# A change to a kernel

A Trainium2 kernel in raw Bass for eight cores. Each change is traced through the code before it is run; then its result is given, and at the end why.

## The inputs

From the reference program:

~~~python
kernel_name = 'mk_seq_postln_d1_jaxref_r8_698a29'
_drawn_inputs = setup_inputs
def setup_inputs(seed: int=0):
    np.random.seed(seed)
    _w = jnp.asarray
    def _L0_attn_setup():
        import jax, jax.numpy as jnp
        import numpy as np
        B, L = (4, 256)
        D_MODEL, D_INNER, D_STATE, DT_RANK, D_CONV = (128, 256, 16, 64, 4)
        key = jax.random.key(seed)
        ks = jax.random.split(key, 10)
        s = lambda k, shape, sc: jax.random.normal(k, shape, dtype=jnp.float32) * sc
        return {'x': s(ks[0], (B, L, D_MODEL), 1.0), 'W_in': s(ks[1], (2 * D_INNER, D_MODEL), D_MODEL ** (-0.5)), 'conv_w': s(ks[2], (D_INNER, D_CONV), D_CONV ** (-0.5)), 'conv_b': s(ks[3], (D_INNER,), 0.02), 'A_log': jnp.log(jnp.arange(1, D_STATE + 1, dtype=jnp.float32)), 'D': jnp.ones((D_INNER,), dtype=jnp.float32), 'W_x': s(ks[4], (DT_RANK + 2 * D_STATE, D_INNER), D_INNER ** (-0.5)), 'W_dt': s(ks[5], (D_INNER, DT_RANK), DT_RANK ** (-0.5)), 'b_dt': s(ks[6], (D_INNER,), 0.02) - 4.0, 'W_out': s(ks[7], (D_MODEL, D_INNER), D_INNER ** (-0.5))}
    _L0_attn_in = _L0_attn_setup()
    def _L0_ffn_setup():
        import jax, jax.numpy as jnp
        import numpy as np
        E = 8
        K = 2
        D = 128
        P = 512
        key = jax.random.key(seed)
        ks = jax.random.split(key, 8)
        s = lambda fan_in: 1.0 / np.sqrt(fan_in)
        x = jax.random.normal(ks[0], (2, 256, D), dtype=jnp.float32)
        W1 = jax.random.normal(ks[1], (E, D, P), dtype=jnp.float32) * s(D)
        b1 = jax.random.normal(ks[2], (E, P), dtype=jnp.float32) * 0.01
        W2 = jax.random.normal(ks[3], (E, P, D), dtype=jnp.float32) * s(P)
        b2 = jax.random.normal(ks[4], (E, D), dtype=jnp.float32) * 0.01
        Wr = jax.random.normal(ks[5], (D, E), dtype=jnp.float32) * s(D)
        br = jax.random.normal(ks[6], (E,), dtype=jnp.float32) * 0.01
        return {'x': x, 'W1': W1, 'b1': b1, 'W2': W2, 'b2': b2, 'Wr': Wr, 'br': br}
    _L0_ffn_in = _L0_ffn_setup()
    _d = {'L0_attn_x': _L0_attn_in['x'], 'L0_attn_W_in': _L0_attn_in['W_in'], 'L0_attn_conv_w': _L0_attn_in['conv_w'], 'L0_attn_conv_b': _L0_attn_in['conv_b'], 'L0_attn_A_log': _L0_attn_in['A_log'], 'L0_attn_D': _L0_attn_in['D'], 'L0_attn_W_x': _L0_attn_in['W_x'], 'L0_attn_W_dt': _L0_attn_in['W_dt'], 'L0_attn_b_dt': _L0_attn_in['b_dt'], 'L0_attn_W_out': _L0_attn_in['W_out'], 'L0_ffn_W1': _L0_ffn_in['W1'], 'L0_ffn_b1': _L0_ffn_in['b1'], 'L0_ffn_W2': _L0_ffn_in['W2'], 'L0_ffn_b2': _L0_ffn_in['b2'], 'L0_ffn_Wr': _L0_ffn_in['Wr'], 'L0_ffn_br': _L0_ffn_in['br']}
    _x0 = _d['L0_attn_x']
    _d['L0_attn_x'] = jax.random.normal(jax.random.fold_in(jax.random.key(seed), 1), (4, 1024, 128), dtype=_x0.dtype)
    del _x0
    return _d
def setup_inputs(seed=0):
    import zlib
    import numpy as np
    out = dict(_drawn_inputs(seed))
    spreads = {'L0_attn_D': (1.0, 0.2)}
    factors = {'L0_attn_b_dt': 64.0,
     'L0_ffn_b1': 8.0,
     'L0_ffn_b2': 8.0,
     'L0_attn_W_x': 8.0,
     'L0_attn_W_dt': 8.0,
     'L0_attn_A_log': 8.0}
    for name, (base, spread) in spreads.items():
        noise = np.random.default_rng([zlib.crc32(name.encode()), seed]).standard_normal(out[name].shape)
        drawn = base * np.exp(spread * noise) if base else spread * noise
        out[name] = jnp.asarray(drawn.astype(out[name].dtype))
    for name, factor in factors.items():
        out[name] = (out[name] * factor).astype(out[name].dtype)
    return out
~~~

## The kernel

This version passes the check below. Parts that the changes do not touch are left out, as marked.

~~~python
from contextlib import ExitStack
import numpy as np
import concourse.bass as bass
from concourse import mybir
F32 = mybir.dt.float32
F32R = mybir.dt.float32r
U8 = mybir.dt.uint8
ALU = mybir.AluOpType
ACT = mybir.ActivationFunctionType
AX_X = mybir.AxisListType.X
CORES = 8
P = 128
EPS = 1e-5
# ... lines 14 to 27 stand in the diff
    TC = HALF // CHUNKS
    NT = TC // P
    TAPS = 4
    assert DM == P and DH == 2 and RK == 64 and NS == 16 and NE == 8 and NC == 4 and HALF == 512 and TILES == 4
    widths = [("conv_w", DH * TAPS), ("conv_b", DH), ("d", DH), ("b1", NE * NC), ("b2", NE), ("wr", NE), ("br", NE),
              ("alog", NS), ("flag", 1)]
    at, col = {}, 0
    for name, width in widths:
        at[name] = slice(col, col + width)
        col += width
    NV = col
    NP = NS // 2
    PAIRS = CHUNKS * NP
    EF_RING, ABAR_RING, RING = 7, 6, 2
# ... lines 42 to 46 left out
    PAIR = 2 * DH * ROW
# ... lines 48 to 54 left out
    def sb(name, shape, dt=F32, scope=ctx):
        return scope.enter_context(nc.sbuf_tensor(name, shape, dt))
    def ps(name, shape):
        return ctx.enter_context(nc.psum_tensor(name, shape, F32))
    def sem(name):
        return ctx.enter_context(nc.semaphore(name))
    with ctx:
        mats = sb("mats", [P, 2 * DH + 2, P])
        wx, wout, ident, later_t = mats[:, 0:DH], mats[:, DH:2 * DH], mats[:, 2 * DH], mats[:, 2 * DH + 1]
        ones = sb("ones", [P, P])
        select = sb("select", [P, 2 * NS], F32R)
        w_in = sb("w_in", [P, 2 * DI])
        wdt = sb("wdt", [RK + 1, DI])
        vec = sb("vec", [P, NV])
        conv_w = vec[:, at["conv_w"]].rearrange("p (h k) -> p h k", h=DH)
        conv_b, d_skip, b1, b2, wr, br, alog, flag = (
            vec[:, at[n]] for n in ("conv_b", "d", "b1", "b2", "wr", "br", "alog", "flag"))
        a_exp, a_neg = sb("a_exp", [P, NS]), sb("a_neg", [P, NS])
        wr_hi, wr_lo = sb("wr_hi", [P, NE], F32R), sb("wr_lo", [P, NE], F32R)
        w1_hi, w1_lo = sb("w1_hi", [P, NE, PF], F32R), sb("w1_lo", [P, NE, PF], F32R)
        not_first = sb("not_first", [P, NT, NE])
# ... lines 76 to 81 stand in the diff
        b_warm = sb("b_warm", [P, TILES, NS, 2])
        u_w, u_m, dt_m = sb("u_w", [P, TILES, DI]), sb("u_m", [P, DH, HALF]), sb("dt_m", [P, DH, HALF])
        drive = [sb(f"drive{i}", [P, PAIR]) for i in range(RING)]
        h = [sb(f"h{i}", [P, PAIR]) for i in range(RING)]
        hc = [sb(f"hc{i}", [P, 2, DH, TC]) for i in range(RING)]
        carry = sb("carry", [P, NS, DH])
        acc = [sb(f"acc{c}", [P, 2, DH, TC]) for c in range(CHUNKS)]
        gated_y, skip = sb("gated_y", [P, DH, TC]), sb("skip", [P, DH, HALF])
        x1 = sb("x1", [P, TILES, DM])
# ... lines 91 to 103 left out
        w2 = sb("w2", [P, NE, NC, DM], scope=before_ctx)
# ... lines 105 to 108 left out
        w2_lo = sb("w2_lo", [P, NE, NC, DM], F32R)
# ... lines 110 to 112 left out
        ef = [e[:, 0:TILES * DI].rearrange("p (c d) -> p c d", c=TILES) for e in ef_room]
        w1_raw = hidden[:].rearrange("p a b -> p (a b)").rearrange("p (e f) -> p e f", e=NE)
        weight_flat = weight[:].rearrange("p e t -> p (e t)")
        xs_w = weight_flat[:, 0:DH * HALF].rearrange("p (h t) -> p h t", h=DH)
        dt_w = weight_flat[:, DH * HALF:2 * DH * HALF].rearrange("p (c d) -> p c d", c=TILES)
        abar_flat = abar[:].rearrange("p n r -> p (n r)")
# ... lines 119 to 126 stand in the diff
        b_copies = [weight_flat[:, i * 2 * TC:(i + 1) * 2 * TC] for i in range(len(POOL_DRIVES))]
        drive_rooms = [*drive, *ef_room[0:4]]
        DRIVE_ROOM = [n % RING for n in range(NP)] + [0, 1, 2, 3, 4, 5, 0, 1]
        drive_of = [drive_rooms[i][:] for i in DRIVE_ROOM]
        def unpadded(flat):
            return flat[:, 0:2 * DH * TC].rearrange("p (s h t) -> p s h t", s=2, h=DH)
# ... lines 133 to 137 left out
        dt_late = h[0][:, 0:DI]
        warmup = ef_room[0][:]
        LAST_IN_W2_ROOM = (10, 11, 12, 13)
        w2_hi = [w[:, 0:2 * PF].rearrange("p (e c d) -> p e c d", e=2, c=NC) for w in w2_hi_room[0:NE // 2]]
        hidden_hi = hidden_hi_room[:, 0:EXPERTS_HELD, 0:NC * TC].rearrange("p e (c t) -> p e c t", c=NC)
        hidden_of, hidden_lo = (ring[:].rearrange("p (e c) t -> p e c t", c=NC) for ring in (hidden, hidden_lo_ring))
        A, B, C = ps("A", [P, 1024]), ps("B", [P, 1024]), ps("C", [P, 1024])
# ... lines 145 to 151 stand in the diff
        b_rows, c_rows = (banks[0], banks[2]), (banks[1], banks[3])
        h0_bank = [banks[6 + i][:, DI:DI + 2 * DH].rearrange("p (h s) -> p s h", s=2) for i in range(2)]
        h0_rows_bank = [banks[6 + i][0:2, 0:DI] for i in range(2)]
        states_bank = banks[6]
        wide, y = banks[4:6], banks[6:8]
        y_of = [y[E % 2] for E in range(NE)] + [(banks[7], banks[1], banks[2], banks[6])[e % 4] for e in range(NE)]
        attn_bank = [(banks[7], banks[0])[c][:, 0:TC] for c in range(CHUNKS)]
        x1t_bank = [(banks[6], banks[1])[c][:, 0:TC] for c in range(CHUNKS)]
        score_bank = [(banks[7], banks[2])[c][:, 0:NT * NE] for c in range(CHUNKS)]
# ... lines 161 to 173 stand in the diff
        v_w_ready, v_m_ready, xst_ready = sem("v_w_ready"), sem("v_m_ready"), sem("xst_ready")
        abs_done, exp_done, ln_done, soft_step = (
            [sem(f"{n}_{side}") for side in ("w", "m")] for n in ("abs_done", "exp_done", "ln_done", "soft_step"))
        xst_copied, late_summed = sem("xst_copied"), sem("late_summed")
        dt_w_ready, dt_m_ready, u_w_ready, u_m_ready = sem("dt_w_ready"), sem("dt_m_ready"), sem("u_w_ready"), sem("u_m_ready")
        a_exp_ready, a_ready, later_ready = sem("a_exp_ready"), sem("a_ready"), sem("later_ready")
        e_ready, f_pool, f_dve, h0_ready = sem("e_ready"), sem("f_pool"), sem("f_dve"), sem("h0_ready")
        carry_ready, carried = sem("carry_ready"), sem("carried")
        abar_ready, b_ready, c_ready = sem("abar_ready"), sem("b_ready"), sem("c_ready")
        drive_dve, drive_pool, scan_done, hc_done = sem("drive_dve"), sem("drive_pool"), sem("scan_done"), sem("hc_done")
        heads_cleared, handed_on, hc_summed = sem("heads_cleared"), sem("handed_on"), sem("hc_summed")
        b_spread, b_copied = sem("b_spread"), sem("b_copied")
        acc_added = [sem(f"acc_added{c}") for c in range(CHUNKS)]
        h0_copied, b_warm_cleared = sem("h0_copied"), sem("b_warm_cleared")
        ef_read = sem("ef_read")
        dx_ready, skip_ready, sum_step, gated, attn_ready, res_done = (
            sem("dx_ready"), sem("skip_ready"), sem("sum_step"), sem("gated"), sem("attn_ready"), sem("res_done"))
        ln1_step, ln1_pow, ln1_done = sem("ln1_step"), sem("ln1_pow"), sem("ln1_done")
        ln2_step, ln2_pow, ln2_done = sem("ln2_step"), sem("ln2_pow"), sem("ln2_done")
        x1t_ready, x1t_hi_done, x1t_lo_done = sem("x1t_ready"), sem("x1t_hi_done"), sem("x1t_lo_done")
        score_ready, router_step, router_exp, route_turned, route_copied = (
            sem("score_ready"), sem("router_step"), sem("router_exp"), sem("route_turned"), sem("route_copied"))
        route_stored = sem("route_stored")
        weight_loaded = [sem(f"weight_loaded{i}") for i in range(4)]
        w1_hi_done, w1_split = sem("w1_hi_done"), sem("w1_split")
        w2_hi_done, w2_split = sem("w2_hi_done"), sem("w2_split")
        hidden_hi_act, hidden_hi_dve, hidden_lo_pool, hidden_lo_dve = (
            sem("hidden_hi_act"), sem("hidden_hi_dve"), sem("hidden_lo_pool"), sem("hidden_lo_dve"))
# ... lines 202 to 208 stand in the diff
        LO_ON_POOL = [(e, j) for e, j in HALVES if e < FFN_AHEAD and j == 0]
        LO_ON_DVE = [half for half in HALVES if half not in LO_ON_POOL]
        def half_of(ring, e, j):
            return ring[:, e % (EXPERTS_HELD), j * NC // 2:(j + 1) * NC // 2]
        def hidden_room_free(engine, e, j):
# ... lines 214 to 217 left out
        def hidden_rounded(engine, e, j):
            if (e, j) in HI_ON_ACT:
                engine.wait_ge(hidden_hi_act, HI_ON_ACT.index((e, j)) + 1)
            else:
                engine.wait_ge(hidden_hi_dve, HI_ON_DVE.index((e, j)) + 1)
# ... lines 223 to 243 left out
            return rows(pair)[:, :, :, 1:]
        def f_count(s):
            return 2 + sum(q not in F_ON_DVE for q in range(1, s + 1))
        def for_halves(bank):
            return bank.rearrange("p (s t) -> p s t", s=2).unsqueeze(2).to_broadcast([P, 2, DH, TC])
# ... lines 249 to 262 stand in the diff
                sp.wait_ge(route_stored, 16 * (c + 1))
                for k in range(4):
                    if c > 0:
                        sp.wait_ge(y_taken, NE * (c - 1) + 2 * k + 2)
                    else:
                        sp.wait_ge(drive_pool, len(POOL_DRIVES))
                    sp.dma_start(weight[:, 2 * k:2 * k + 2, :],
                                 route_dram[c, 2 * k:2 * k + 2].partition_broadcast(P)).then_inc(weight_loaded[k], 16)
                if c > 0:
                    sp.wait_ge(ln2_done, c)
                    sp.dma_start(out[(c - 1) * TC:c * TC].rearrange("(t p) c -> p t c", p=P),
                                 x1[:, tiles(c - 1), :]).then_inc(out_stored, 16)
            sp.wait_ge(ln2_done, CHUNKS)
            sp.dma_start(out[(CHUNKS - 1) * TC:].rearrange("(t p) c -> p t c", p=P),
                         x1[:, tiles(CHUNKS - 1), :]).then_inc(out_stored, 16)
            sp.wait_ge(out_stored, 16 * CHUNKS)
        @block.gpsimd
        def _(pool):
            pool.memset(not_first[:], 1.0).then_inc(pool_set, 1)
            pool.memset(minus_half[:], -0.5).then_inc(pool_set, 1)
            pool.memset(euler[:], float(np.e)).then_inc(pool_set, 1)
# ... lines 284 to 286 left out
            def rest_of_w1(k):
                two = slice(2 * k, 2 * k + 2)
                pool.wait_ge(w1_hi_done, k + 1)
                pool.tensor_tensor(w1_lo[:, two], w1_raw[:, two], w1_hi[:, two].bitcast(F32), ALU.subtract).then_inc(w1_split, 1)
# ... lines 291 to 301 left out
            for k, half in enumerate((late, early)):
                pool.wait_ge(xst_copied, 1)
                pool.wait_ge(dt_w_ready, k + 1)
                pool.tensor_tensor(u_w[:, half], dt_w[:, half], u_w[:, half], ALU.mult).then_inc(u_w_ready, 1)
            pool.wait_ge(u_w_ready, 2)
            for k, half in enumerate((late, early)):
                pool.wait_ge(e_ready, k + 1)
                pool.tensor_tensor(ef[0][:, half], ef[0][:, half], u_w[:, half], ALU.mult).then_inc(f_pool, 1)
            for s in range(1, NS):
                if s not in F_ON_DVE:
                    pool.wait_ge(e_ready, s + 2)
                    pool.tensor_tensor(ef[s % EF_RING][:], ef[s % EF_RING][:], u_w[:], ALU.mult).then_inc(f_pool, 1)
# ... lines 314 to 320 left out
            def gated_skip(c):
                pool.wait_ge(gate_ready, c + 1)
                pool.wait_ge(dx_ready, DH)
                pool.tensor_tensor(skip[:, :, tokens(c)], skip[:, :, tokens(c)], gate[:, :, tokens(c)],
                                   ALU.mult).then_inc(skip_ready, 1)
            def drive_in(n):
                i = POOL_DRIVES.index(n)
# ... lines 328 to 331 left out
                u = u_m[:, :, tokens(n // NP)].unsqueeze(1).to_broadcast([P, 2, DH, TC])
                pool.tensor_tensor(steps(drive_of[n]), u, for_halves(b_copies[i]), ALU.mult).then_inc(drive_pool, 1)
            def power(step, value, done, v, r):
                pool.wait_ge(step, value)
                pool.tensor_tensor(r[:], v[:], minus_half[:], ALU.pow).then_inc(done, 1)
# ... lines 337 to 344 left out
            def rest_of_w2(k):
                pool.wait_ge(w2_hi_done, k + 1)
                pool.wait_ge(y_ready, 2 * k + 2)
                pool.tensor_tensor(w2_lo[:, 2 * k:2 * k + 2], w2[:, 2 * k:2 * k + 2], w2_hi[k].bitcast(F32),
# ... lines 349 to 385 left out
            add_expert(1, 2)
            power(ln2_step, LN, ln2_pow, vareps2, rstd2)
            for e in range(3, NE - 2):
                add_expert(1, e)
            power(ln2_step, 2 * LN, ln2_pow, vareps2, rstd2)
# ... lines 391 to 415 stand in the diff
            def soft_exp(side, e, k):
                w = columns(1 - k)
                act.wait_ge(abs_done[side], k + 1)
                act.activation(e[:, w], e[:, w], ACT.Exp, scale=(1.0, -1.0)[side]).then_inc(exp_done[side], 1)
            def soft_ln(side, e, log, k):
                w = columns(1 - k)
                act.wait_ge(exp_done[side], k + 1)
# ... lines 423 to 442 stand in the diff
            act.wait_ge(xdbl_m_ready, 1)
            act.copy(dt_rank_m[0:RK, :], xdbl_bank[0:RK, :]).then_inc(main_copied, 1)
            soft_ln(0, e_w, l_w, 0)
            soft_ln(0, e_w, l_w, 1)
            act.copy(bc_parts[RK:P, :], xdbl_bank[RK:P, :]).then_inc(main_copied, 1)
            act.copy(bc_low, xdbl_bank[RK + 2 * NS:P, :]).then_inc(main_copied, 1)
# ... lines 449 to 451 left out
            for j in range(2):
                ins = act.copy(b_warm[:, :, j::2, j], bw_bank[:, :, j::2])
            ins.then_inc(warm_copied, 1)
            for k in range(2):
                act.wait_ge(v_m_ready, k + 1)
                act.activation(e_m[:, columns(1 - k)], vm_bank[1 - k], ACT.Abs).then_inc(abs_done[1], 1)
            for k in range(2):
# ... lines 459 to 464 stand in the diff
                act.activation(ef[s % EF_RING][:], later_bank, ACT.Exp, scale=a_neg[:, s:s + 1]).then_inc(e_ready, 1)
            def decay(c, s):
                n = c * NP + s // 2
                if n == 0:
                    act.wait_ge(dt_m_ready, 2)
# ... lines 470 to 475 left out
            def copy_h0_rows(k):
# ... lines 477 to 479 left out
                act.copy(h0_rows[k % 2], h0_rows_bank[k % 2]).then_inc(h0_copied, 1)
            def carry_out(k):
                act.wait_ge(scan_done, k + 1)
                act.copy(carry[:, 2 * k:2 * k + 2, :], rows(h[k % RING][:])[:, :, :, TC]).then_inc(carried, 1)
            act.wait_ge(a_ready, 1)
            for k, half in enumerate((slice(TILES // 2, TILES), slice(0, TILES // 2))):
                act.wait_ge(later_ready, k + 1)
                act.activation(ef[0][:, half], later_bank[:, half], ACT.Exp, scale=a_neg[:, 0:1]).then_inc(e_ready, 1)
# ... lines 488 to 490 left out
            for s in range(NS - AHEAD):
# ... lines 492 to 497 left out
                if s == 7:
                    round_w1(3)
            def hand_on(n):
# ... lines 501 to 503 left out
                act.copy(heads(drive_of[n]), carry[:, 2 * k:2 * k + 2, :]).then_inc(handed_on, 1)
            def copy_b(i):
                act.wait_ge(b_spread, i + 1)
                act.wait_ge(acc_added[0], max(n for n in range(NP) if HC_ROOM[n] in (2, 3)))
                act.copy(b_copies[i], wide[i % 2]).then_inc(b_copied, 1)
# ... lines 509 to 515 left out
            act.preload_act_table(ACT.Silu)
# ... lines 517 to 520 left out
            for c in range(CHUNKS):
                act.wait_ge(z_ready, c + 1)
                act.activation(gate[:, :, tokens(c)], z_bank[c].rearrange("p (h t) -> p h t", h=DH),
                               ACT.Silu).then_inc(gate_ready, 1)
# ... lines 525 to 536 left out
            def x1_hi(c):
# ... lines 538 to 540 left out
                act.copy(x1t_hi[:], x1t_bank[c]).then_inc(x1t_hi_done, 1)
            def rows_of_route(c):
# ... lines 543 to 545 left out
                act.copy(route_rows[:], route_bank[c]).then_inc(route_copied, 1)
            def round_w2(k):
                if k == 0:
                    act.wait_ge(w2_loaded, 16)
                act.wait_ge(scan_done, LAST_IN_W2_ROOM[k] + 1)
                act.copy(w2_hi[k], w2[:, 2 * k:2 * k + 2]).then_inc(w2_hi_done, 1)
            def gelus(c):
                for pair in range(NE * NC // 2):
# ... lines 554 to 563 left out
                    for j in range(2):
                        ins = act.activation(hidden[:, (2 * G + j) % HIDDEN, :], wide[G % 2][:, j * TC:(j + 1) * TC],
                                             ACT.Gelu_apprx_tanh, bias=b1[:, 2 * pair + j:2 * pair + j + 1])
                    ins.then_inc(gelu_done, 1)
                    e, j = divmod(pair, 2)
                    if c > 0 and j == 1 and (e, 0) in HI_ON_ACT:
                        act.wait_ge(gelu_done, G)
                        hidden_room_free(act, e, 0)
                        act.copy(half_of(hidden_hi, e, 0), half_of(hidden_of, e, 0)).then_inc(hidden_hi_act, 1)
# ... lines 573 to 577 left out
            gelus(0)
            x1_hi(1)
            gelus(1)
        @block.vector
        def _(dve):
            dve.memset(warmup, 0.0).then_inc(warmup_set, 1)
# ... lines 584 to 611 stand in the diff
            dve.wait_ge(mats_loaded, 16)
            dve.tensor_tensor(select[:], ident[:, RK:RK + 2 * NS], ident[:, RK + 2 * NS:P], ALU.add).then_inc(select_set, 1)
            for k in range(2):
                w = columns(1 - k)
                dve.wait_ge(v_w_ready, k + 1)
                dve.tensor_scalar(e_w[:, w], A[:, w], EXP_CAP, None, ALU.min).then_inc(abs_done[0], 1)
            def softplus(side, bank, e, log, poly, small, dt, done):
                def begin(k):
                    w = columns(1 - k)
                    dve.wait_ge(exp_done[side], k + 1)
                    dve.tensor_scalar(poly[:, w], e[:, w], -0.5, 1.0, ALU.mult, ALU.add).then_inc(soft_step[side], 1)
                    dve.tensor_scalar(small[:, w], e[:, w], LOG1P_SMALL, None, ALU.is_lt).then_inc(soft_step[side], 1)
                def square(k, stepped):
                    w = columns(1 - k)
                    dve.wait_ge(soft_step[side], stepped)
                    dve.tensor_tensor(poly[:, w], poly[:, w], e[:, w], ALU.mult).then_inc(soft_step[side], 1)
                def mend(k, stepped):
                    w = columns(1 - k)
                    dve.wait_ge(soft_step[side], stepped)
                    dve.wait_ge(ln_done[side], k + 1)
                    dve.copy_predicated(log[:, w], small[:, w], poly[:, w]).then_inc(soft_step[side], 1)
                def add(k, stepped):
                    w = columns(1 - k)
                    dve.wait_ge(soft_step[side], stepped)
                    if side == 0:
                        dve.tensor_tensor(dt[:, w], bank[:, w], log[:, w], ALU.max).then_inc(done, 1)
                    else:
                        dve.scalar_tensor_tensor(out=dt[:, w], in0=bank[:, w], scalar=0.0, in1=log[:, w], op0=ALU.max,
                                                 op1=ALU.add).then_inc(done, 1)
# ... lines 641 to 651 left out
            dve.tensor_scalar(a_neg[:], a_exp[:], -1.0, None, ALU.mult).then_inc(a_ready, 1)
# ... lines 653 to 655 left out
            dve.wait_ge(xs_ready, 2 * DH)
            dve.tensor_tensor(u_m[:], dt_m[:], xs_m[:], ALU.mult).then_inc(u_m_ready, 1)
            def carry_in(k):
# ... lines 659 to 661 left out
                dve.tensor_scalar(heads(drive_of[k]), h0_bank[k % 2], flag[:, 0:1], None, ALU.mult).then_inc(carry_ready, 1)
            def drive_in(n):
                if n == 0:
                    dve.wait_ge(u_m_ready, 1)
                i = DVE_DRIVES.index(n)
                dve.wait_ge(b_ready, i + 1)
                drive_room_free(dve, n)
                u = u_m[:, :, tokens(n // NP)].unsqueeze(1).to_broadcast([P, 2, DH, TC])
                dve.tensor_tensor(steps(drive_of[n]), u, for_halves(b_rows[i % 2]), ALU.mult).then_inc(drive_dve, 1)
            def scan(n):
                c, k = divmod(n, NP)
                if n in POOL_DRIVES:
                    dve.wait_ge(drive_pool, POOL_DRIVES.index(n) + 1)
                else:
                    dve.wait_ge(drive_dve, DVE_DRIVES.index(n) + 1)
# ... lines 677 to 688 left out
                dve.tensor_tensor_scan(h[n % RING][:], abar_of[n], drive_of[n], 0.0, ALU.mult, ALU.add).then_inc(scan_done, 1)
            def times_c(n):
# ... lines 691 to 698 left out
                elif before in PE_ADDS:
                    dve.wait_ge(hc_summed, PE_ADDS.index(before) + 1)
                else:
                    dve.wait_ge(acc_added[before // NP], max(before % NP, 1))
                dve.tensor_tensor(hc_of[n], steps(h[n % RING][:]), for_halves(c_rows[n % 2]), ALU.mult).then_inc(hc_done, 1)
# ... lines 704 to 714 left out
            def gate_y_first():
# ... lines 716 to 721 left out
                dve.tensor_tensor(gated_y[:], gated_y[:], gate[:, :, tokens(0)], ALU.mult).then_inc(gated, 1)
            def gate_y_end():
# ... lines 724 to 729 left out
                dve.tensor_tensor(gated_y[:], gated_y[:], gate[:, :, tokens(1)], ALU.mult).then_inc(gated, 1)
            def statistics(c, st, mv, ve, step):
                first = (2 * NT + 1) * c
                for i in range(NT):
                    dve.bn_stats(st[:, i, :], x1[:, c * NT + i, :]).then_inc(step, 1)
# ... lines 735 to 739 left out
            def normalise(c, powered, mv, r, done):
                dve.wait_ge(powered, c + 1)
                for i in range(NT):
                    ins = dve.tensor_scalar(x1[:, c * NT + i, :], x1[:, c * NT + i, :], mv[:, i, 0:1], r[:, i:i + 1],
                                            ALU.subtract, ALU.mult)
                ins.then_inc(done, 1)
            def residual(c):
                dve.wait_ge(attn_ready, c + 1)
                if c == 0:
                    dve.wait_ge(x_tok_loaded, 16)
                dve.tensor_tensor(x1[:, tiles(c), :], attn_bank[c].rearrange("p (t d) -> p t d", t=NT), x1[:, tiles(c), :],
# ... lines 751 to 755 left out
            def over_experts(column):
                return column.unsqueeze(2).to_broadcast([P, NT, NE])
            def router(c):
# ... lines 759 to 761 left out
                dve.tensor_tensor(score[:], score_bank[c].rearrange("p (t e) -> p t e", t=NT),
                                  br.unsqueeze(1).to_broadcast([P, NT, NE]), ALU.add).then_inc(router_step, 1)
# ... lines 764 to 776 left out
                dve.tensor_tensor_scan(rank[:].rearrange("p t e -> p (t e)"), not_first[:].rearrange("p t e -> p (t e)"),
                                       equal[:].rearrange("p t e -> p (t e)"), 0.0, ALU.mult,
# ... lines 779 to 781 left out
                dve.tensor_scalar(room[:], n_above[:], -1.0, 2.0, ALU.mult, ALU.add).then_inc(router_step, 1)
# ... lines 783 to 785 left out
                dve.tensor_tensor(rank[:], rank[:], equal[:], ALU.mult).then_inc(router_step, 1)
# ... lines 787 to 791 left out
                dve.tensor_tensor(emask[:], escore[:], chosen[:], ALU.mult).then_inc(router_step, 1)
# ... lines 793 to 799 left out
                dve.tensor_tensor(route[:], emask[:], over_experts(einv[:]), ALU.mult).then_inc(router_step, 1)
            def weigh(c, e):
# ... lines 802 to 808 left out
                dve.scalar_tensor_tensor(out=(weighted[e % 2] if e else total[c % 2])[:], in0=y_of[E][:, 0:TC],
                                         scalar=b2[:, e:e + 1], in1=weight[:, e, :], op0=ALU.add, op1=ALU.mult).then_inc(y_taken, 1)
# ... lines 811 to 821 left out
            def add_experts(c):
                dve.wait_ge(sum_ready, c + 1)
                dve.tensor_tensor(x1[:, tiles(c), :], sum_bank[c].rearrange("p (t d) -> p t d", t=NT), x1[:, tiles(c), :],
# ... lines 825 to 835 left out
            def decayed(s):
                dve.wait_ge(u_w_ready, 2)
                dve.wait_ge(e_ready, s + 2)
                dve.tensor_tensor(ef[s % EF_RING][:], ef[s % EF_RING][:], u_w[:], ALU.mult).then_inc(f_dve, 1)
# ... lines 840 to 910 left out
                if e == 2:
                    norm2_end(0)
            add_experts(1)
            statistics2(1)
            norm2_end(1)
# ... lines 916 to 938 stand in the diff
                ins = pe.matmul(xdbl_bank[0:RK, :], wx[:, i, 0:RK], xs_w[:, i, :], start=(i == 0), stop=(i == DH - 1))
            ins.then_inc(xdbl_w_ready, 1)
            for t in range(TILES):
                for i in range(DH):
                    ins = pe.transpose(xst_bank[:, t, i * P:(i + 1) * P], xs_w[:, i, t * P:(t + 1) * P], ident)
            ins.then_inc(xst_ready, 1)
            pe.wait_ge(warm_copied, 1)
            pe.wait_ge(dve_set, 1)
            pe.wait_ge(wdt_loaded, 16)
            for t in reversed(range(TILES)):
                ins = pe.matmul(vw_bank[:, t, :], dt_rank_w[:, t * P:(t + 1) * P], wdt[:], start=True, stop=True)
                if t % 2 == 0:
                    ins.then_inc(v_w_ready, 1)
            for i in range(DH):
# ... lines 953 to 959 stand in the diff
                                    stop=(i == DH - 1))
            ins.then_inc(b_warm_ready, 1)
            pe.wait_ge(main_copied, 1)
            for i in reversed(range(DH)):
                pe.matmul(vm_bank[i], wdt[:, i * P:(i + 1) * P], dt_rank_m[:], start=True, stop=True).then_inc(v_m_ready, 1)
# ... lines 965 to 970 left out
            pe.matmul(later_bank[:, 0:2, :], ones[:], dt_late.unsqueeze(1).to_broadcast([P, 2, DI]), start=True, stop=False)
# ... lines 972 to 976 left out
            for _ in range(3):
                pe.matmul(banks[7], ident, x_sb[:, 0:512], start=True, stop=True)
            def spread(bank, first, n, ready):
                c, k = divmod(n, NP)
                for j in range(2):
                    row = first + 2 * k + j
                    ins = pe.matmul(bank[:, j * TC:(j + 1) * TC], select[RK:P, row:row + 1].to_broadcast([RK, P]),
                                    bc_parts[RK:P, tokens(c)], start=True, stop=True)
                ins.then_inc(ready, 1)
            def rows_of_b(n):
# ... lines 987 to 992 left out
                if n in DVE_DRIVES:
                    i = DVE_DRIVES.index(n)
# ... lines 995 to 1007 left out
            def start_state(s, of_tiles=tuple(reversed(range(TILES)))):
                k = s // 2
                for t in of_tiles:
# ... lines 1011 to 1018 left out
                    elif s in F_ON_DVE:
                        pe.wait_ge(f_dve, F_ON_DVE.index(s) + 1)
# ... lines 1021 to 1044 left out
            def x1_turn(c):
                pe.wait_ge(ln1_done, c + 1)
                for t in range(NT):
                    ins = pe.transpose(x1t_bank[c][:, t * P:(t + 1) * P], x1[:, c * NT + t, :], ident)
# ... lines 1049 to 1079 left out
            def second_layer(c, e):
                E = NE * c + e
                if E == 0:
                    pe.wait_ge(w2_loaded, 16)
# ... lines 1084 to 1093 left out
                if c > 0:
                    pe.wait_ge(w2_split, e // 2 + 1)
                    for k in range(NC):
                        if k % 2 == 0:
                            half = e, k // 2
                            if half in LO_ON_POOL:
                                pe.wait_ge(hidden_lo_pool, LO_ON_POOL.index(half) + 1)
                            else:
                                pe.wait_ge(hidden_lo_dve, LO_ON_DVE.index(half) + 1)
# ... lines 1103 to 1106 left out
                for k in range(NC):
                    if k % 2 == 0:
                        pe.wait_ge(gelu_done, (NC * E + k) // 2 + 1)
                    ins = pe.matmul(y_of[E][:, 0:TC], w2[:, e, k, :], hidden[:, (NC * E + k) % HIDDEN, :], start=(k == 0),
# ... lines 1111 to 1127 left out
                for t in range(NT):
                    w = slice(t * P, (t + 1) * P)
                    ins = pe.matmul(sum_bank[c][:, w], weighted[(NE - 1) % 2][:, w], ident, start=False, stop=(t == NT - 1))
                ins.then_inc(sum_ready, 1)
            def keep_warm(bank, count):
                for _ in range(count):
# ... lines 1134 to 1139 stand in the diff
                                    start=True, stop=True)
                ins.then_inc(z_ready, 1)
            LATE_STATES = 2
            rows_of_b(0)
            rows_of_c(0)
            for k in range(NP):
# ... lines 1146 to 1182 left out
            def experts(c):
# ... lines 1184 to 1201 left out
            keep_warm(banks[6], 3)
            rows_then("turn", 0)
            x1_turn(0)
            keep_warm(banks[7], 1)
            experts(0)
# ... lines 1207 to 1209 left out
            experts(1)
            sum_turn(1)
def layout(inputs):
    x = np.asarray(inputs["L0_attn_x"])
    batches, length, width = x.shape
    half = length // 2
    per_batch = CORES // batches
    w_x = np.asarray(inputs["L0_attn_W_x"])
    w_dt = np.asarray(inputs["L0_attn_W_dt"])
    inner, rank = w_dt.shape
    halves = lambda v: np.asarray(v).reshape(inner // P, P).T
    every = lambda v: np.broadcast_to(np.asarray(v), (P, len(v)))
    conv_w = np.asarray(inputs["L0_attn_conv_w"])
    b1 = np.asarray(inputs["L0_ffn_b1"])
    vec = np.concatenate([
        conv_w.reshape(inner // P, P, -1).transpose(1, 0, 2).reshape(P, -1),
        halves(inputs["L0_attn_conv_b"]), halves(inputs["L0_attn_D"]),
        b1.reshape(-1, P).T, np.asarray(inputs["L0_ffn_b2"]).T, np.asarray(inputs["L0_ffn_Wr"]),
        every(inputs["L0_ffn_br"]), every(inputs["L0_attn_A_log"])], axis=1)
    as_tiles = lambda w: w.reshape(inner // P, P, P).transpose(1, 0, 2)
# ... lines 1230 to 1239 stand in the diff
    for core in range(CORES):
# ... lines 1241 to 1248 stand in the diff
    from concourse import bacc
# ... lines 1250 to 1258 stand in the diff
~~~

## The check

Each version is built for the chip and then run in the instruction-level simulator with its race detector on. The run must end, and the outputs must be finite and agree with the reference within bounds. A version can fail by a data race, a semaphore race, a deadlock, NaN or inf, wrong values, a read of memory that it has not written, or a refusal by the build. The simulator fills memory that was never written with NaN and refuses most reads of bytes that still belong to an earlier tile. The race detector takes semaphore waits and drains, with what follows from them, as order. Queue order serves between TensorE's matmuls and transposes, except in the row-tile case below; on another engine it does not order a compute instruction's write after an earlier compute instruction's read, whatever the distance. It also counts as data races, when nothing orders them, two engines on one PSUM bank and 32-partition quadrant, reads included; two matmuls from different row tiles of one tiling mode into one bank and quadrant; and two Pool instructions in which different Q7 cores both read or both write the same 16 partitions, the cores being counted from each operand's start partition. A wait on an engine's compute instruction covers its earlier compute instructions. Most reads of SBUF or PSUM bytes last written under another tensor's name are refused, padding included.

## Change 1, to the kernel above

~~~diff
--- before.py
+++ after.py
@@ -14,14 +14,14 @@
 LOG1P_SMALL = 2.0 ** -8
 EXP_CAP = 40.0
 EXP_LN = "natural_log_exp_and_others"
-def mamba_moe_half(nc, xt, x_tok_in, w_in_in, taps_in, mats_in, wdt_in, vec_in, w1_in, w2_in, out):
-    DM, TOKENS = xt.shape
-    HALF = TOKENS // 2
+def mamba_moe_half(nc, xt, x_tok_in, w_in_in, mats_in, wdt_in, vec_in, w1_in, w2_in, out):
+    DM, HALF = xt.shape[1:]
+    TOKENS = 2 * HALF
     DI = wdt_in.shape[1]
     DH = DI // P
     RK = wdt_in.shape[0] - 1
     NS = (P - RK) // 4
-    NE, _, PF = w1_in.shape
+    NE, PF = 2 * w1_in.shape[0], w1_in.shape[3]
     NC = PF // P
     TILES = HALF // P
     CHUNKS = 2
@@ -76,6 +76,7 @@
         minus_half = sb("minus_half", [P, NT])
         euler = sb("euler", [P, NT])
         x_sb = sb("x_sb", [P, TOKENS])
+        xr_tail = sb("xr_tail", [P, DH, TAPS - 1])
         xs_m = sb("xs_m", [P, DH, HALF])
         gate = sb("gate", [P, DH, HALF])
         bc_parts = sb("bc_parts", [P, HALF], F32R)
@@ -119,8 +120,6 @@
         WIDE = DH * HALF
         e_w, l_w, p_w, e_m, l_m, p_m = (abar_flat[:, i * WIDE:(i + 1) * WIDE] for i in range(6))
         small_w, small_m = (h[1][:, i * WIDE // 4:(i + 1) * WIDE // 4].bitcast(U8) for i in range(2))
-        tap_rows, w_taps = (drive[i][:, 0:TAPS * P].rearrange("p (k c) -> p k c", k=TAPS)
-                            for i in range(2))
         dt_rank_w, dt_rank_m = (hc[1][0:RK + 1, i].rearrange("p h t -> p (h t)") for i in range(2))
         bc_low = hc[0][RK + 2 * NS:P].rearrange("p s h t -> p (s h t)")[:, 0:HALF]
         h0_rows = [w[0:2, 0:DI] for w in weighted]
@@ -145,7 +144,6 @@
         bank6, bank7 = ps("bank6", [P, 512]), ps("bank7", [P, 512])
         banks = [A[:, 0:512], A[:, 512:1024], B[:, 0:512], B[:, 512:1024], C[:, 0:512], C[:, 512:1024], bank6[:], bank7[:]]
         xr_bank, z_bank, xdbl_bank = banks[0:4], banks[4:6], banks[6]
-        tail_bank = banks[7][:, 0:TAPS - 1]
         bw_bank = banks[7][:, 0:TILES * NS].rearrange("p (c s) -> p c s", c=TILES)
         vw_bank, vm_bank = A[:].rearrange("p (c d) -> p c d", c=TILES), banks[2:4]
         xst_bank = later_bank = C[:].rearrange("p (c d) -> p c d", c=TILES)
@@ -161,13 +159,13 @@
         route_bank = [(banks[7], banks[3])[c][0:NE, 0:TC] for c in range(CHUNKS)]
         sum_bank = [(banks[6], banks[0])[c][:, 0:TC] for c in range(CHUNKS)]
         route_dram = nc.dram_tensor("route_scratch", (CHUNKS, NE, TC), F32, kind="Internal").ap()
-        w_in_loaded, xw_loaded, xm_loaded, vec_loaded = sem("w_in_loaded"), sem("xw_loaded"), sem("xm_loaded"), sem("vec_loaded")
+        w_xr_loaded, w_z_loaded = sem("w_xr_loaded"), sem("w_z_loaded")
+        xw_loaded, xm_loaded, vec_loaded = sem("xw_loaded"), sem("xm_loaded"), sem("vec_loaded")
         mats_loaded, wdt_loaded, w1_loaded = sem("mats_loaded"), sem("wdt_loaded"), [sem(f"w1_loaded{i}") for i in range(4)]
         w2_loaded, x_tok_loaded = sem("w2_loaded"), sem("x_tok_loaded")
-        tap_rows_loaded, w_taps_ready = sem("tap_rows_loaded"), sem("w_taps_ready")
         warmup_set, dve_set, pool_set, wr_split, select_set = (
             sem("warmup_set"), sem("dve_set"), sem("pool_set"), sem("wr_split"), sem("select_set"))
-        xr_ready, conv_begun, conv_step = sem("xr_ready"), sem("conv_begun"), sem("conv_step")
+        xr_ready, conv_begun, conv_step, tail_copied = sem("xr_ready"), sem("conv_begun"), sem("conv_step"), sem("tail_copied")
         xs_ready, z_ready, gate_ready = sem("xs_ready"), sem("z_ready"), sem("gate_ready")
         xdbl_w_ready, b_warm_ready, warm_copied = sem("xdbl_w_ready"), sem("b_warm_ready"), sem("warm_copied")
         xdbl_m_ready, main_copied, bc_ready = sem("xdbl_m_ready"), sem("main_copied"), sem("bc_ready")
@@ -202,7 +200,6 @@
         w1_ready, gelu_done, y_ready, y_taken, ffn_added = (
             sem("w1_ready"), sem("gelu_done"), sem("y_ready"), sem("y_taken"), sem("ffn_added"))
         sum_ready, sum_taken, out_stored = sem("sum_ready"), sem("sum_taken"), sem("out_stored")
-        XR_ORDER, CONV_ON_DVE, CONV_ON_PE = (0, 2, 1, 3), (0, 2, 3), 1
         HALVES = [(e, j) for e in range(NE) for j in range(2)]
         HI_ON_ACT = [(e, j) for e, j in HALVES if e >= FFN_AHEAD and j == 0]
         HI_ON_DVE = [half for half in HALVES if half not in HI_ON_ACT]
@@ -249,14 +246,16 @@
         block = ctx.enter_context(nc.Block())
         @block.sync
         def _(sp):
-            sp.dma_start(w_in[:], w_in_in).then_inc(w_in_loaded, 16)
-            sp.dma_start(x_sb[:, 0:HALF], xt[:, 0:HALF]).then_inc(xw_loaded, 16)
-            sp.dma_start(x_sb[:, HALF:TOKENS], xt[:, HALF:TOKENS]).then_inc(xm_loaded, 16)
+            sp.dma_start(w_in[:, 0:DI], w_in_in[0]).then_inc(w_xr_loaded, 16)
+            sp.dma_start(x_sb[:, 0:HALF], xt[0]).then_inc(xw_loaded, 16)
+            sp.dma_start(x_sb[:, HALF:TOKENS], xt[1]).then_inc(xm_loaded, 16)
+            sp.dma_start(mats[:], mats_in).then_inc(mats_loaded, 16)
+            sp.dma_start(wdt[:], wdt_in).then_inc(wdt_loaded, 16)
             for k in range(4):
-                sp.dma_start(w1_raw[:, 2 * k:2 * k + 2], w1_in[2 * k:2 * k + 2].rearrange("e d f -> d e f")).then_inc(
-                    w1_loaded[k], 16)
-            sp.dma_start(w2[:], w2_in.rearrange("e (c p) d -> p e c d", p=P)).then_inc(w2_loaded, 16)
-            sp.dma_start(x1[:], x_tok_in.rearrange("(t p) c -> p t c", p=P)).then_inc(x_tok_loaded, 16)
+                sp.dma_start(w1_raw[:, 2 * k:2 * k + 2], w1_in[k]).then_inc(w1_loaded[k], 16)
+            sp.dma_start(w_in[:, DI:2 * DI], w_in_in[1]).then_inc(w_z_loaded, 16)
+            sp.dma_start(w2[:], w2_in).then_inc(w2_loaded, 16)
+            sp.dma_start(x1[:], x_tok_in).then_inc(x_tok_loaded, 16)
             for c in range(CHUNKS):
                 sp.wait_ge(route_copied, c + 1)
                 sp.dma_start(route_dram[c], route_rows[:]).then_inc(route_stored, 16)
@@ -391,25 +390,19 @@
         @block.scalar
         def _(act):
             act.dma_start(vec[:], vec_in).then_inc(vec_loaded, 16)
-            act.dma_start(tap_rows, taps_in.partition_broadcast(P)).then_inc(tap_rows_loaded, 16)
-            act.dma_start(mats[:], mats_in).then_inc(mats_loaded, 16)
-            act.dma_start(wdt[:], wdt_in).then_inc(wdt_loaded, 16)
             act.preload_act_table(ACT.Silu)
             def conv_begin(k):
                 dst = xs_w if k < DH else xs_m[:]
                 i = k % DH
-                act.wait_ge(xr_ready, XR_ORDER.index(k) + 1)
+                act.wait_ge(xr_ready, k + 1)
                 act.activation(dst[:, i, :], xr_bank[k], ACT.Identity, bias=conv_b[:, i:i + 1],
                                scale=conv_w[:, i, TAPS - 1:TAPS]).then_inc(conv_begun, 1)
+            def copy_tail(k):
+                act.copy(xr_tail[:, k, :], xr_bank[k][:, HALF - (TAPS - 1):HALF]).then_inc(tail_copied, 1)
             def silu_x(k):
                 dst = xs_w if k < DH else xs_m[:]
-                if k in CONV_ON_DVE:
-                    act.wait_ge(conv_step, (TAPS - 1) * (CONV_ON_DVE.index(k) + 1))
-                    act.activation(dst[:, k % DH, :], dst[:, k % DH, :], ACT.Silu).then_inc(xs_ready, 1)
-                else:
-                    act.wait_ge(xr_ready, XR_ORDER.index(k) + 1)
-                    act.activation(dst[:, k % DH, :], xr_bank[k], ACT.Silu,
-                                   bias=conv_b[:, k % DH:k % DH + 1]).then_inc(xs_ready, 1)
+                act.wait_ge(conv_step, (TAPS - 1) * (k + 1))
+                act.activation(dst[:, k % DH, :], dst[:, k % DH, :], ACT.Silu).then_inc(xs_ready, 1)
             def round_w1(k):
                 act.wait_ge(w1_loaded[k], 16)
                 act.copy(w1_hi[:, 2 * k:2 * k + 2], w1_raw[:, 2 * k:2 * k + 2]).then_inc(w1_hi_done, 1)
@@ -423,20 +416,22 @@
                 act.activation(log[:, w], e[:, w], ACT.Ln, bias=1.0).then_inc(ln_done[side], 1)
             act.wait_ge(vec_loaded, 16)
             conv_begin(0)
+            conv_begin(1)
+            copy_tail(0)
+            copy_tail(1)
             conv_begin(2)
+            silu_x(0)
+            conv_begin(3)
             act.copy(wr_hi[:], wr).then_inc(wr_split, 1)
+            silu_x(1)
             round_w1(0)
-            silu_x(0)
-            round_w1(1)
-            silu_x(1)
-            conv_begin(3)
             silu_x(2)
-            round_w1(2)
             act.wait_ge(xdbl_w_ready, 1)
             act.copy(dt_rank_w[0:RK, :], xdbl_bank[0:RK, :]).then_inc(warm_copied, 1)
             act.wait_ge(xst_ready, 1)
             act.copy(u_w[:], xst_bank).then_inc(xst_copied, 1)
             silu_x(3)
+            round_w1(1)
             act.preload_act_table_set(EXP_LN)
             soft_exp(0, e_w, 0)
             soft_exp(0, e_w, 1)
@@ -459,6 +454,7 @@
                 soft_exp(1, e_m, k)
             for k in range(2):
                 soft_ln(1, e_m, l_m, k)
+            round_w1(2)
             def decay_to_end(s):
                 if s >= EF_RING:
                     act.wait_ge(ef_read, s - EF_RING + 1)
@@ -584,28 +580,25 @@
             dve.memset(ones[:], 1.0)
             dve.memset(dt_rank_w[RK:RK + 1, :], 1.0)
             dve.memset(dt_rank_m[RK:RK + 1, :], 1.0).then_inc(dve_set, 1)
-            dve.wait_ge(w_in_loaded, 16)
-            dve.wait_ge(tap_rows_loaded, 16)
-            w_of_unit = w_in[:, CONV_ON_PE * P:(CONV_ON_PE + 1) * P].unsqueeze(1).to_broadcast([P, TAPS, P])
-            dve.tensor_tensor(w_taps, w_of_unit, tap_rows, ALU.mult).then_inc(w_taps_ready, 1)
             def conv_taps(k):
                 dst = xs_w if k < DH else xs_m[:]
                 i = k % DH
-                done = (TAPS - 1) * CONV_ON_DVE.index(k)
-                dve.wait_ge(conv_begun, CONV_ON_DVE.index(k) + 1)
+                done = (TAPS - 1) * k
+                dve.wait_ge(conv_begun, k + 1)
+                if k >= DH:
+                    dve.wait_ge(tail_copied, DH)
                 for back in range(1, TAPS):
                     tap = conv_w[:, i, TAPS - 1 - back:TAPS - back]
                     if back > 1:
                         dve.wait_ge(conv_step, done)
                     if k >= DH:
-                        end = tail_bank if k - DH == CONV_ON_PE else xr_bank[k - DH][:, HALF - (TAPS - 1):HALF]
-                        dve.scalar_tensor_tensor(out=dst[:, i, 0:back], in0=end[:, TAPS - 1 - back:], scalar=tap,
+                        dve.scalar_tensor_tensor(out=dst[:, i, 0:back], in0=xr_tail[:, i, TAPS - 1 - back:], scalar=tap,
                                                  in1=dst[:, i, 0:back], op0=ALU.mult, op1=ALU.add)
                     ins = dve.scalar_tensor_tensor(out=dst[:, i, back:HALF], in0=xr_bank[k][:, 0:HALF - back], scalar=tap,
                                                    in1=dst[:, i, back:HALF], op0=ALU.mult, op1=ALU.add)
                     ins.then_inc(conv_step, 1)
                     done += 1
-            for k in CONV_ON_DVE:
+            for k in range(2 * DH):
                 conv_taps(k)
             dve.wait_ge(wr_split, 1)
             dve.tensor_tensor(wr_lo[:], wr, wr_hi[:].bitcast(F32), ALU.subtract).then_inc(wr_split, 1)
@@ -916,23 +909,16 @@
         @block.tensor
         def _(pe):
             pe.wait_ge(warmup_set, 1)
-            pe.matmul(banks[7], warmup[:, 0:P], warmup[:, 0:512], start=True, stop=True)
-            pe.wait_ge(w_in_loaded, 16)
+            for _ in range(2):
+                pe.matmul(banks[7], warmup[:, 0:P], warmup[:, 0:512], start=True, stop=True)
+            pe.wait_ge(w_xr_loaded, 16)
             pe.wait_ge(xw_loaded, 16)
-            for k in XR_ORDER:
+            for k in range(2 * DH):
                 i, side = k % DH, k // DH
-                if side:
+                if k == DH:
                     pe.wait_ge(xm_loaded, 16)
-                if k != CONV_ON_PE:
-                    ins = pe.matmul(xr_bank[k], w_in[:, i * P:(i + 1) * P], x_sb[:, side * HALF:(side + 1) * HALF], start=True,
-                                    stop=True)
-                else:
-                    pe.wait_ge(w_taps_ready, 1)
-                    for back in range(TAPS):
-                        ins = pe.matmul(xr_bank[k][:, back:HALF], w_taps[:, TAPS - 1 - back, :], x_sb[:, 0:HALF - back],
-                                        start=(back == 0), stop=(back == TAPS - 1))
-                    ins = pe.matmul(tail_bank, w_in[:, k * P:(k + 1) * P], x_sb[:, HALF - (TAPS - 1):HALF], start=True, stop=True)
-                ins.then_inc(xr_ready, 1)
+                pe.matmul(xr_bank[k], w_in[:, i * P:(i + 1) * P], x_sb[:, side * HALF:(side + 1) * HALF], start=True,
+                          stop=True).then_inc(xr_ready, 1)
             pe.wait_ge(mats_loaded, 16)
             for i in range(DH):
                 pe.wait_ge(xs_ready, i + 1)
@@ -953,7 +939,7 @@
                 pe.wait_ge(xs_ready, DH + i + 1)
                 ins = pe.matmul(xdbl_bank, wx[:, i, :], xs_m[:, i, :], start=(i == 0), stop=(i == DH - 1))
             ins.then_inc(xdbl_m_ready, 1)
-            pe.wait_ge(conv_step, (TAPS - 1) * len(CONV_ON_DVE))
+            pe.wait_ge(conv_step, (TAPS - 1) * 2 * DH)
             for t in range(TILES):
                 for i in range(DH):
                     ins = pe.matmul(bw_bank[:, t, :], xs_w[:, i, t * P:(t + 1) * P], wx[:, i, RK:RK + NS], start=(i == 0),
@@ -1134,6 +1120,7 @@
                     pe.matmul(bank, ident, w_in[:, 0:512], start=True, stop=True)
             def gate_z(c):
                 pe.wait_ge(e_ready, NS + 1)
+                pe.wait_ge(w_z_loaded, 16)
                 main = slice(HALF + c * TC, HALF + (c + 1) * TC)
                 for i in range(DH):
                     ins = pe.matmul(z_bank[c][:, i * TC:(i + 1) * TC], w_in[:, DI + i * P:DI + (i + 1) * P], x_sb[:, main],
@@ -1230,10 +1217,15 @@
     mats = np.concatenate([
         as_tiles(np.concatenate([w_x, w_x[rank:]], axis=0).T), as_tiles(np.asarray(inputs["L0_attn_W_out"]).T),
         np.eye(P, dtype=np.float32)[:, None], np.tri(P, k=-1, dtype=np.float32)[:, None]], axis=1)
+    in_parts = lambda w, n: w.reshape(w.shape[0], n, -1).transpose(1, 0, 2)
+    w1 = np.asarray(inputs["L0_ffn_W1"])
+    w2 = np.asarray(inputs["L0_ffn_W2"])
+    experts = len(w1)
     shared = {
-        "w_in": np.asarray(inputs["L0_attn_W_in"]).T,
+        "w_in": in_parts(np.asarray(inputs["L0_attn_W_in"]).T, 2),
         "w_dt": np.concatenate([w_dt.T, np.asarray(inputs["L0_attn_b_dt"])[None]], axis=0),
-        "taps": conv_w[P:2 * P].T, "mats": mats, "w1": np.asarray(inputs["L0_ffn_W1"]), "w2": np.asarray(inputs["L0_ffn_W2"]),
+        "mats": mats, "w1": w1.reshape(experts // 2, 2, *w1.shape[1:]).transpose(0, 2, 1, 3),
+        "w2": w2.reshape(experts, -1, P, width).transpose(2, 0, 1, 3),
     }
     shared = {f"in_{name}": np.ascontiguousarray(a) for name, a in shared.items()}
     cores = []
@@ -1241,8 +1233,8 @@
         b, second = divmod(core, per_batch)
         main = x[b, second * half:(second + 1) * half]
         warm = x[b, 0:half] if second else np.zeros((half, width), x.dtype)
-        cores.append({**shared, "in_x_t": np.ascontiguousarray(np.concatenate([warm, main], axis=0).T),
-                      "in_x_tok": np.ascontiguousarray(main),
+        cores.append({**shared, "in_x_t": np.ascontiguousarray(np.stack([warm.T, main.T])),
+                      "in_x_tok": np.ascontiguousarray(main.reshape(half // P, P, width).transpose(1, 0, 2)),
                       "in_vec": np.concatenate([vec, np.full((P, 1), float(second), np.float32)], axis=1)})
     return cores, (batches, length, width)
 def kernel(**inputs):
@@ -1250,9 +1242,9 @@
     from concourse.bass_utils import run_bass_kernel_spmd
     cores, shape = layout(inputs)
     nc = bacc.Bacc("TRN2", target_bir_lowering=False, num_devices=1)
-    names = ["x_t", "x_tok", "w_in", "taps", "mats", "w_dt", "vec", "w1", "w2"]
+    names = ["x_t", "x_tok", "w_in", "mats", "w_dt", "vec", "w1", "w2"]
     args = [nc.dram_tensor(f"in_{n}", cores[0][f"in_{n}"].shape, F32, kind="ExternalInput").ap() for n in names]
-    out = nc.dram_tensor("out", cores[0]["in_x_tok"].shape, F32, kind="ExternalOutput").ap()
+    out = nc.dram_tensor("out", (shape[0] * shape[1] // CORES, shape[2]), F32, kind="ExternalOutput").ap()
     mamba_moe_half(nc, *args, out)
     r = run_bass_kernel_spmd(nc, cores, core_ids=list(range(CORES)))
     return np.concatenate([r.results[c]["out"] for c in range(CORES)], axis=0).reshape(shape)
~~~

### Trace

1. Hunks in order.
 - Signature and shapes: `taps_in` goes; `DM, HALF = xt.shape[1:]`; `NE, PF` come from the new `w1_in` shape.
 - New SBUF tensor `xr_tail` [128, 2, 3].
 - `tap_rows`, `w_taps` and `tail_bank` (bank 7) removed.
 - Semaphores: `w_in_loaded` splits into `w_xr_loaded` and `w_z_loaded`; `tail_copied` added; the tap semaphores removed.
 - `XR_ORDER`, `CONV_ON_DVE`, `CONV_ON_PE` removed.
 - SP queue: `w_in` in two halves; `mats` and `wdt` move here from ACT; weights and `x1` arrive in SBUF order.
 - ACT: `copy_tail` added, `silu_x` made uniform, the opening order and the `round_w1` calls moved.
 - DVE: tap product removed; `conv_taps` runs for all four k and takes tails from `xr_tail`.
 - PE: two warm-up matmuls, four plain projections; the `conv_step` wait becomes 12; `gate_z` waits on `w_z_loaded`.
 - Host: layouts, names and the shape of `out`.

2. Shapes. `w_in` transposed is [128, 512]; `in_parts(..., 2)` gives [2, 128, 256], and `w_in_in[0]` fills columns 0 to 255, the xr half, as `w_in[:, 0:DI]` needs. `xt` is [2, 128, 512], so DM = 128, HALF = 512 and TOKENS = 1024. `w1` goes [8, 128, 512] to [4, 2, 128, 512] to [4, 128, 2, 512]; NE = 2 * 4 = 8 and PF = 512. `w1_in[k]` is [128, 2, 512], matching `w1_raw[:, 2k:2k+2]`. `w2` becomes [128, 8, 4, 128] and `x_tok` [128, 4, 128]. `out` is [4 * 1024 / 8, 128] = [512, 128]. All agree with their destinations and the assert holds.

3. Does the projection and conv chain make progress? PE raises `xr_ready` to 1, 2, 3, 4 for k = 0..3, and `conv_begin(k)` waits k + 1. ACT runs begins 0 and 1, tails 0 and 1, begin 2, then `silu_x(0)`, which waits `conv_step` 3. DVE `conv_taps(0)` needs only `conv_begun` 1, so it delivers 3. `conv_begin(3)` precedes `silu_x(1)` (waits 6). `conv_taps(2)` needs `conv_begun` 3 and `tail_copied` 2, both issued earlier on ACT; it delivers 9 for `silu_x(2)`. `conv_taps(3)` delivers 12 for `silu_x(3)` and for PE's wait `(TAPS - 1) * 2 * DH` = 12. No cycle in this chain.

4. Are the tails right and written first? `copy_tail(k)` copies columns 509 to 511 of bank k into `xr_tail[:, k, :]`. For k >= 2, back = 1 reads `xr_tail[:, i, 2:]` (token 511), back = 2 reads two values and back = 3 reads three, matching `dst[:, i, 0:back]`. The wait `tail_copied >= DH` = 2 comes before the first read, so the writes are ordered. Both tensor inputs are now in SBUF and start at partition 0, so the quadrant hazard does not arise. This closes.

5. Which engines touch banks 0 and 1 while the taps run? `xr_bank = banks[0:4]`. The ACT sequence is:
 `conv_begin(0)`, `conv_begin(1)`, `copy_tail(0)`, `copy_tail(1)`.
 `conv_begin(0)` reads bank 0 and raises `conv_begun` to 1. DVE's `conv_taps(0)` waits `conv_begun, k + 1` = 1 and then reads `xr_bank[k][:, 0:HALF - back]` from bank 0 three times (511, 510 and 509 columns). `copy_tail(0)` reads `xr_bank[k][:, HALF - (TAPS - 1):HALF]` of bank 0, issued after `conv_begin(1)`. Does anything order that copy against the taps of k = 0?

6. On the ACT side, `copy_tail` contains no wait at all, and the last wait before it is `xr_ready` 2 from PE. Nothing there depends on `conv_step`. On the DVE side, the `tail_copied` wait stands under `if k >= DH`, so k = 0 and k = 1 skip it. `conv_begun` 1 covers `conv_begin(0)` but not the later copy. The two reads are therefore unordered.

7. Could the columns or the read-only character make it harmless? The tail is columns 509 to 511 and the taps reach at most column 510, but the Trainium skill's PSUM page states that two engines on the same bank and quadrant collide whatever the address, a ScalarE read with a VectorE read included. All 128 partitions, hence all four quadrants, are in both accesses. The check counts such read pairs as data races.

8. Do they meet in time? By the Trainium skill's ScalarE figures, `conv_begin(1)` over 512 columns lasts several hundred ns after `conv_begin(0)`. DVE at one element per cycle needs about 0.53 µs of streaming per tap, and the three taps of k = 0 wait on each other, so they occupy bank 0 for over 1.5 µs from `conv_begun` 1. If DVE starts promptly, `copy_tail(0)` falls inside that window. DVE's work before it is only memsets in the printed lines, which run during the loads. If PE delivers k = 1 late the gap grows, but by one matmul, since k = 1 waits on no new load.

9. Bank 1: `conv_taps(1)` waits `conv_begun` 2, reached by `conv_begin(1)`, while `copy_tail(1)` still lies ahead on ACT. This is the same missing order; in time DVE is likely still on k = 0, so bank 0 is met first. Banks 2 and 3 have no such copy: `conv_begin(2)` and `conv_begin(3)` precede their taps through `conv_begun` 3 and 4.

10. Reuse of the banks by PE. `vw_bank` (banks 0, 1) is written after `warm_copied` 1, which follows `silu_x(2)`, hence `conv_step` 9 and both tail copies. `vm_bank` (banks 2, 3) is written after `main_copied` 1, which follows `silu_x(3)`, hence `conv_step` 12. `bw_bank` in bank 7 has no tail left to protect. These close.

11. Loads and moved work. `mats_loaded` and `wdt_loaded` keep their waits. `gate_z` waits `w_z_loaded` before reading columns from 256. `keep_warm` reads `w_in[:, 0:512]`; the printed calls come after the state loop, and any earlier call or the place of `gate_z` is in lines left out. The `round_w1` calls still run as 0, 1, 2, 3, so `w1_hi_done` keeps its meaning; some of the Pool waits on it are left out. `xr_tail` adds 24 bytes per partition, so space is no issue here.

12. Forecast: the deciding fault is the unordered pair of reads on PSUM bank 0, ACT's `copy_tail(0)` against DVE's `conv_taps(0)`, with the same missing order on bank 1. It comes early in the kernel, before any other suspect, and no printed semaphore stands between the two accesses. Values and progress otherwise look sound, so a data race by bank conflict is expected.

Verdict before the run: it fails with a data race (chance of passing: 5 in 100).

### Result

The version failed with a data race.

~~~text
PsumBankConflict: PSUM bank conflict (core 0): Activation READ(A) and the earlier DVE READ(A) both use PSUM bank 0, partitions 0-31, and nothing orders them: the earlier instruction is DVE instruction #5 and engine Activation is only synchronized with DVE instructions through #1.
Prior Instruction I-653 : DVE TensorScalarPtr wait:S[conv_begun]>=1 out=[dt.float32@weight_set+1:[[2048, 128], [1, 511]]] in=[dt.float32@A_set:[[1024, 128], [1, 511]], dt.float32@vec_set+2:[[85, 128], [1, 1]], dt.float32@weight_set+1:[[2048, 128], [1, 511]]] op0=AluOpType.mult reverse0=False op1=AluOpType.add reverse1=False apply_transpose=False is_tensor_scalar_addr=False is_scalar_tensor_tensor=True is_tensor_tensor_scan=False negate_second_output=False  update:S[conv_step]++1
Current Instruction I-262 : ACT TensorCopy out=[dt.float32@xr_tail_set:[[6, 128], [1, 3]]] in=[dt.float32@A_set+509:[[1024, 128], [1, 3]]]  update:S[tail_copied]++1
~~~

## Trying a fix

Steps 5 and 6 found this pair: I-262 is `copy_tail(0)` reading columns from A+509, and I-653 is the first tap of `conv_taps(0)`, waiting only on `conv_begun` 1. Step 9 names the bank 1 twin. Each tail copy must finish before that bank's taps begin.

~~~diff
--- before.py
+++ after.py
@@ -417,6 +417,6 @@
             act.wait_ge(vec_loaded, 16)
             conv_begin(0)
+            copy_tail(0)
             conv_begin(1)
-            copy_tail(0)
             copy_tail(1)
             conv_begin(2)
@@ -586,6 +586,5 @@
                 done = (TAPS - 1) * k
                 dve.wait_ge(conv_begun, k + 1)
-                if k >= DH:
-                    dve.wait_ge(tail_copied, DH)
+                dve.wait_ge(tail_copied, min(k + 1, DH))
                 for back in range(1, TAPS):
                     tap = conv_w[:, i, TAPS - 1 - back:TAPS - back]
~~~

The taps of k = 0 and 1 now wait for `tail_copied` 1 and 2, so ACT's last reads of banks 0 and 1 precede them; k = 2 and 3 keep the count 2. `copy_tail` itself waits on nothing from DVE, so no cycle arises, and no count total changes. What remains is a fault that the early stop hid, likely around the moved `round_w1` calls or the left-out uses of `w_in`. Chance of passing: 85 in 100.

The patched version passed the check.

The pass confirms the repair for the simulator; the patched version was not run on a chip. The try says that each tail copy "must finish before that bank's taps begin", which is stricter than the rule. Either order would do: the taps of k = 0 and 1 do not read `xr_tail`, so by the code `copy_tail(k)` could instead wait for `conv_step` 3(k + 1) and run after them. That order was not run. The DVE wait cures the fault. By the code it would order both banks without the ACT reordering, which only puts `copy_tail(0)` before `conv_begin(1)`; neither hunk was run alone. The taps of k = 0 and 1 give up their overlap with their own tail copies. No later fault showed in this check, so the forecast's worry about left-out lines was not borne out.

## Why change 1 failed

The rule comes from the Trainium skill's PSUM page and the message alike: two engines on one bank and quadrant collide, reads included, at any address. The page measured ScalarE reads against VectorE reads as raising `PSUM_COLLISION` with wrong data, so a chip would be harmed too if the two overlap; that was not run here. The kernel before the change had no ACT tail copy: its DVE read the tails from `tail_bank` or `xr_bank`.

The trace in hindsight. Steps 5 to 7 decided it; the first tap, which ends at column 510, even shares columns 509 and 510 with the copy, though the bank alone is enough.

Step 9 says "This is the same missing order" for bank 1. That holds in the code: `conv_begun` 2 does not cover `copy_tail(1)`. The message names only bank 0; the repair orders both copies before their taps.

Step 8's timing is an estimate that the verdict did not need. Step 11 left the place of `gate_z`, early `keep_warm` calls and some Pool waits to lines left out; the pass of the patched version settles these for the simulator, with step 2's shapes and step 3's progress, now with the earlier `tail_copied` waits on DVE.

To carry over. When a PSUM read is added on ACT or moved to it, check that something that counts as order, such as a semaphore wait, orders it against every DVE access and every TensorE write to the same bank and 32-partition quadrant, DVE reads included. Either side may come first; a count raised by an earlier ACT instruction does not cover the later read.
